# A change to a kernel

A Trainium2 kernel in raw Bass. Each change is traced through the code before it is run; then its result is given, and at the end why.

## The inputs

The reference program's inputs, by name, type and shape:

~~~text
x: float32 [16, 128, 128]
ctx_1024: float32 [16, 77, 128]
condB_pt: float32 [16]
condB_tau: float32 [16]
fside_BxS2_0: float32 [16, 77]
_lenS2: int32 [16]
L0_xcond_W_a: float32 [128, 128]
L0_xcond_W_c: float32 [128, 256]
L0_ffn_W1: float32 [8, 128, 512]
L0_ffn_b1: float32 [8, 512]
L0_ffn_W2: float32 [8, 512, 128]
L0_ffn_b2: float32 [8, 128]
L0_ffn_Wr: float32 [128, 8]
L0_ffn_br: float32 [8]
L0_ffn_gamma: float32 [128]
L0_ffn_beta: float32 [128]
L1_xcond_Wq: float32 [128, 128]
L1_xcond_bq: float32 [128]
L1_xcond_Wk: float32 [128, 128]
L1_xcond_bk: float32 [128]
L1_xcond_Wv: float32 [128, 128]
L1_xcond_bv: float32 [128]
L1_xcond_Wo: float32 [128, 128]
L1_xcond_bo: float32 [128]
L1_ffn_weight: float32 [128, 128]
L1_ffn_bias: float32 [128]
L2_xcond_Wq: float32 [128, 128]
L2_xcond_bq: float32 [128]
L2_xcond_Wk: float32 [128, 128]
L2_xcond_bk: float32 [128]
L2_xcond_Wv: float32 [128, 128]
L2_xcond_bv: float32 [128]
L2_xcond_Wo: float32 [128, 128]
L2_xcond_bo: float32 [128]
L2_ffn_W1: float32 [8, 128, 256]
L2_ffn_b1: float32 [8, 256]
L2_ffn_W3: float32 [8, 128, 256]
L2_ffn_b3: float32 [8, 256]
L2_ffn_W2: float32 [8, 256, 128]
L2_ffn_b2: float32 [8, 128]
L2_ffn_Wg: float32 [128, 8]
L2_ffn_bg: float32 [8]
L2_ffn_Wf: float32 [128, 128]
L2_ffn_bf: float32 [128]
L3_xcond_Wq: float32 [128, 128]
L3_xcond_bq: float32 [128]
L3_xcond_Wk: float32 [128, 128]
L3_xcond_bk: float32 [128]
L3_xcond_Wv: float32 [128, 128]
L3_xcond_bv: float32 [128]
L3_xcond_Wo: float32 [128, 128]
L3_xcond_bo: float32 [128]
L3_ffn_Wr: float32 [128, 4]
L3_ffn_br: float32 [4]
L3_ffn_We1: float32 [4, 128, 512]
L3_ffn_be1: float32 [4, 512]
L3_ffn_We2: float32 [4, 512, 128]
L3_ffn_be2: float32 [4, 128]
~~~

## The kernel

This version passes the check below. Parts that the changes do not touch are left out, as marked.

~~~python
from contextlib import ExitStack
import concourse.bass as bass
from concourse import mybir
F32 = mybir.dt.float32
BF16 = mybir.dt.bfloat16
I32 = mybir.dt.int32
U32 = mybir.dt.uint32
ACT = mybir.ActivationFunctionType
ALU = mybir.AluOpType
AX = mybir.AxisListType.X
NB = 16
T = 128
D = 128
S = 77
H = 16
DH = D // H
G = 4
NG = NB // G
Q4 = 4
# ... lines 20 to 36 left out
class Chain:
    def __init__(self, engine, semaphore, settled=None):
        self.engine, self.semaphore, self.settled = engine, semaphore, settled
        self.base, self.count, self.loop = 0, 0, None
    def link(self, instruction):
        self.count += 1
        instruction.then_inc(self.semaphore, 1)
        self.engine.wait_ge(self.semaphore, self.base + self.count)
    def settle(self, instruction):
        self.link(instruction)
        self.engine.sem_inc(self.settled, 1)
# ... lines 48 to 57 left out
def after(engine, semaphore, value):
    if not isinstance(value, int) or value > 0:
        engine.wait_ge(semaphore, value)
# ... lines 61 to 68 left out
def valid(n):
    return not isinstance(n, int) or 0 <= n < NB
def spread(ap, axis, n):
    shape = list(ap.shape)
    return ap.unsqueeze(axis).broadcast_to(shape[:axis] + [n] + shape[axis:])
# ... lines 74 to 96 left out
        self.scale, self.inverse = sb(name + "_scale", narrow), sb(name + "_inverse", narrow)
# ... lines 98 to 119 left out
def allocate(nc, ctx):
    r = Resident()
    def sb(name, shape, dt=F32):
        return ctx.enter_context(nc.sbuf_tensor(name, shape, dt))
    r.x = sb("x_res", [T, NB, D])
    r.ctx_rows = sb("ctx_rows", [S, NB, D])
    r.ctx_cols = sb("ctx_cols", [D, NB, S])
    r.ident = sb("ident", [128, 128])
    r.ones128 = sb("ones128", [16, 128])
    r.ones3 = sb("ones3", [128, 128], BF16)
    r.bias3 = sb("bias3", [128, NROWS, 128], BF16)
    r.head_mask = sb("head_mask", [D, H])
    r.tau = sb("tau", [128, NB])
# ... lines 133 to 162 left out
    r.banks = ctx.enter_context(nc.psum_tensor("banks", [128, 8, 512], F32))
    r.bank = [r.banks[:, i, :] for i in range(8)]
# ... lines 165 to 167 left out
def setup(nc, r, a, masks, raw):
    with ExitStack() as ctx:
        def sb(name, shape, dt=F32):
            return ctx.enter_context(nc.sbuf_tensor(name, shape, dt))
        def sem(name):
            return signal(ctx, nc.semaphore(name))
# ... lines 174 to 181 left out
        pool_order, dve_order = sem("pool_order0"), sem("dve_order0")
# ... lines 183 to 186 left out
        with nc.Block() as block:
# ... lines 188 to 208 left out
            def _(pool):
# ... lines 210 to 212 left out
                nc.gpsimd.sem_inc(idx_made, 1)
# ... lines 214 to 235 left out
                nc.gpsimd.tensor_tensor(masks.gauss[:, :, :], masks.gauss[:, :, :], masks.gauss[:, :, :], ALU.mult).then_inc(sq_made, 1)
# ... lines 237 to 263 left out
class Norm:
    def __init__(self, nc, ctx, name, n, r, buffers=1):
        self.nc, self.n, self.r, self.buffers = nc, n, r, buffers
        self.stats = ctx.enter_context(nc.sbuf_tensor(name + "_stats", [128, buffers, n, 6], F32))
        self.moments = ctx.enter_context(nc.sbuf_tensor(name + "_moments", [128, buffers, n, 2], F32))
        self.var_eps = ctx.enter_context(nc.sbuf_tensor(name + "_var_eps", [128, buffers, n], F32))
        self.rstd = ctx.enter_context(nc.sbuf_tensor(name + "_rstd", [128, buffers, n], F32))
        self.moments_ready = signal(ctx, nc.semaphore(name + "_moments_ready"))
        self.eps_added = signal(ctx, nc.semaphore(name + "_eps_added"))
        self.rstd_ready = signal(ctx, nc.semaphore(name + "_rstd_ready"))
# ... lines 274 to 280 left out
    def take_rstd(self, pool, p, i):
        pool.wait_ge(self.moments_ready, i + 1)
        self.nc.gpsimd.tensor_tensor(self.var_eps[:, p, :], self.moments[:, p, :, 1], self.r.eps[:, 0:self.n], ALU.add).then_inc(self.eps_added, 1)
        pool.wait_ge(self.eps_added, i + 1)
        self.nc.gpsimd.tensor_tensor(self.rstd[:, p, :], self.var_eps[:, p, :], self.r.half_exp[:, 0:self.n], ALU.pow).then_inc(self.rstd_ready, 1)
# ... lines 286 to 289 left out
class Masks:
    def __init__(self, nc, ctx):
        def sb(name, shape, dt=F32):
            return ctx.enter_context(nc.sbuf_tensor("mask_" + name, shape, dt))
# ... lines 294 to 297 left out
class Raw:
    def __init__(self, nc, ctx):
        def sb(name, shape, dt=F32):
            return ctx.enter_context(nc.sbuf_tensor("raw_" + name, shape, dt))
# ... lines 302 to 308 left out
def window_attention(nc, r, masks, raw, a):
    with ExitStack() as ctx:
        def sb(name, shape, dt=F32):
            return ctx.enter_context(nc.sbuf_tensor("wa_" + name, shape, dt))
        def two(name, shape):
            return [sb(f"{name}{p}", shape) for p in range(2)]
        def sem(name):
            return signal(ctx, nc.semaphore("wa_" + name))
        norm = Norm(nc, ctx, "wa_norm", G, r, buffers=2)
        xn, xnT = sb("xn", [T, G, D]), two("xnT", [D, G, T])
        keys = two("keys", [D, G, S])
        probs, pT = two("probs", [T, G, S]), sb("pT", [S, G, T])
        mx, total, rtotal = sb("mx", [T, G]), sb("total", [T, G]), sb("rtotal", [T, G])
        context, upd = sb("context", [D, G, T]), sb("upd", [T, G, D])
        order_s = sem("dve_order")
        xn_ready, front_psum, keys_ready, scores_psum = sem("xn_ready"), sem("front_psum"), sem("keys_ready"), sem("scores_psum")
        shifted, exp_ready, probs_ready = sem("shifted"), sem("exp_ready"), sem("probs_ready")
        pT_psum, pT_ready, context_psum, context_ready = sem("pT_psum"), sem("pT_ready"), sem("context_psum"), sem("context_ready")
        out_psum, tanh_ready, x_done = sem("out_psum"), sem("tanh_ready"), sem("x_done")
        rows_loaded, w_loaded, parts_made = sem("rows_loaded"), sem("w_loaded"), sem("parts_made")
        bias_stored, bias_loaded, pool_order_s = sem("bias_stored"), sem("bias_loaded"), sem("pool_order")
        b_xnT, b_keys, b_scores, b_pT, b_context = r.bank[0:5]
        b_out = r.bank[5:7]
        STEPS = range(-2, NG + 2)
# ... lines 333 to 336 left out
        with nc.Block() as block:
# ... lines 338 to 391 left out
            def _(dve):
                order = Chain(nc.vector, order_s, sem("settled"))
                link, v = order.link, nc.vector
                for t in STEPS:
                    n = t + 1
                    if group(n):
                        dve.wait_ge(norm.rstd_ready, n + 1)
                        after(dve, front_psum, n)
                        norm.apply(n % 2, [xn[:, k, :] for k in range(G)], [r.x[:, n * G + k, :] for k in range(G)]).then_inc(xn_ready, 1)
                    n = t
                    if group(n):
                        dve.wait_ge(scores_psum, n + 1)
# ... lines 404 to 406 left out
                        link(v.tensor_tensor(p[:, :, :], b_scores[:, 0:G * S].rearrange("p (g s) -> p g s", g=G), masks.keep[:, tiles(n), :], ALU.mult))
                        link(v.tensor_tensor(p[:, :, :], p[:, :, :], masks.neg[:, tiles(n), :], ALU.add))
                        link(v.tensor_reduce(mx[:, :], p[:, :, :], AX, ALU.max))
                        v.tensor_tensor(p[:, :, :], p[:, :, :], spread(mx[:, :], 2, S), ALU.subtract).then_inc(shifted, 1)
                    n = t - 2
                    if group(n):
                        dve.wait_ge(tanh_ready, n + 1)
                        v.tensor_tensor(r.x[:, tiles(n), :], r.x[:, tiles(n), :], upd[:, :, :], ALU.add).then_inc(x_done, 1)
                    n = t + 2
                    if group(n):
                        after(dve, xn_ready, n - 1)
                        norm.take_moments(order, n % 2, [r.x[:, n * G + k, :] for k in range(G)])
                    n = t
                    if group(n):
                        dve.wait_ge(exp_ready, n + 1)
                        after(dve, probs_ready, n)
                        p = probs[n % 2]
                        link(v.tensor_reduce(total[:, :], p[:, :, :], AX, ALU.add))
                        link(v.reciprocal(rtotal[:, :], total[:, :]))
                        link(v.tensor_tensor(p[:, :, :], p[:, :, :], masks.gauss[:, tiles(n), :], ALU.mult))
                        v.tensor_tensor(p[:, :, :], p[:, :, :], spread(rtotal[:, :], 2, S), ALU.mult).then_inc(probs_ready, 1)
                dve.wait_ge(x_done, NG)
            @block.scalar
            def _(act):
                s = nc.scalar
                for t in STEPS:
                    n = t - 1
                    if group(n):
                        act.wait_ge(pT_psum, n + 1)
                        after(act, context_psum, n)
                        s.activation(pT[:, :, :], b_pT[0:S, :], ACT.Copy).then_inc(pT_ready, 1)
                        act.wait_ge(context_psum, n + 1)
                        after(act, out_psum, n)
                        s.activation(context[:, :, :], b_context[:, :], ACT.Copy).then_inc(context_ready, 1)
                    n = t
                    if group(n):
                        act.wait_ge(shifted, n + 1)
                        s.activation(probs[n % 2][:, :, :], probs[n % 2][:, :, :], ACT.Exp).then_inc(exp_ready, 1)
                    n = t + 1
                    if group(n):
                        act.wait_ge(front_psum, n + 1)
                        after(act, out_psum, n - 2)
                        after(act, scores_psum, n - 1)
                        s.activation(xnT[n % 2][:, :, :], b_xnT[:, :], ACT.Copy)
                        s.activation(keys[n % 2][:, :, :], b_keys[:, 0:G * S], ACT.Copy).then_inc(keys_ready, 1)
                    n = t - 1
                    if group(n):
                        act.wait_ge(out_psum, n + 1)
                        after(act, x_done, n)
                        s.activation(upd[:, :, :], b_out[n % 2][:, :], ACT.Tanh).then_inc(tanh_ready, 1)
            @block.tensor
            def _(pe):
                m = nc.tensor
                for t in STEPS:
                    n = t - 1
                    if group(n):
                        pe.wait_ge(probs_ready, n + 1)
                        after(pe, pT_ready, n)
                        for k in range(G):
                            last = m.transpose(b_pT[0:S, T * k:T * k + T], probs[n % 2][:, k, :], r.ident[:, :])
                        last.then_inc(pT_psum, 1)
                    n = t
                    if group(n):
                        pe.wait_ge(keys_ready, n + 1)
                        after(pe, shifted, n)
                        for k in range(G):
                            last = m.matmul(b_scores[:, S * k:S * k + S], xnT[n % 2][:, k, :], keys[n % 2][:, k, :], start=True, stop=True)
                        last.then_inc(scores_psum, 1)
                    n = t - 1
                    if group(n):
                        pe.wait_ge(pT_ready, n + 1)
                        after(pe, context_ready, n)
                        for k in range(G):
                            last = m.matmul(b_context[:, T * k:T * k + T], r.ctx_rows[:, n * G + k, :], pT[:, k, :], start=True, stop=True)
                        last.then_inc(context_psum, 1)
                    n = t
                    if group(n):
                        after(pe, tanh_ready, n - 1)
                        for k in range(G):
                            m.matmul(b_out[n % 2][:, T * k:T * k + T], xnT[n % 2][:, k, :], r.WcT[:, 1, :],
                                     start=(k == 0), stop=False, skip_group_check=True)
                    n = t + 1
                    if group(n):
                        pe.wait_ge(xn_ready, n + 1)
                        after(pe, keys_ready, n)
                        for k in range(G):
                            m.transpose(b_xnT[:, T * k:T * k + T], xn[:, k, :], r.ident[:, :])
                        m.matmul(b_keys[:, 0:G * S], r.WaT[:, :], r.ctx_cols[:, tiles(n), :], start=True, stop=True).then_inc(front_psum, 1)
                    n = t - 1
                    if group(n):
                        pe.wait_ge(context_ready, n + 1)
                        for k in range(G):
                            last = m.matmul(b_out[n % 2][:, T * k:T * k + T], context[:, k, :], r.WcT[:, 0, :],
                                            start=False, stop=(k == G - 1), skip_group_check=True)
                        last.then_inc(out_psum, 1)
def attention(nc, r, L):
    with ExitStack() as ctx:
        def sb(name, shape, dt=F32):
            return ctx.enter_context(nc.sbuf_tensor(f"at{L}_" + name, shape, dt))
        def several(n, name, shape):
            return [sb(f"{name}{p}", shape) for p in range(n)]
        def sem(name):
# ... lines 509 to 540 stand in the diff
                p_ = nc.gpsimd
                for p in range(2):
                    last = p_.memset(v_wide[p][:, :], 0.0)
# ... lines 544 to 574 stand in the diff
                v = nc.vector
                order = Chain(nc.vector, order_s, sem("settled"))
                def moments(i):
                    after(dve, xn_ready, 4 * (i - 1))
                    norm.take_moments(order, i % 2, [r.x[:, n, :] for n in range(i * G, i * G + G)])
                for t in STEPS:
                    n = t
                    if valid(n):
                        dve.wait_ge(scores_psum, n + 1)
# ... lines 584 to 591 stand in the diff
                    n = t - 1
                    if valid(n):
# ... lines 594 to 613 stand in the diff
                def take_pT(n, k):
# ... lines 615 to 651 stand in the diff
                m_ = nc.tensor
# ... lines 653 to 665 stand in the diff
                    for k, (n0, n1) in enumerate(K_PARTS):
                        o = r.bank[k][:, 0:(n1 - n0) * S]
# ... lines 668 to 707 stand in the diff
                            m_.matmul(b_scores[:, g, SC], qT[n % 2][rows, :], k_wide[n % 2][rows, :, :], start=True, stop=False, skip_group_check=True)
                        for g in range(4):
                            rows = slice(32 * g, 32 * g + 3)
# ... lines 711 to 732 stand in the diff
            return ctx.enter_context(nc.sbuf_tensor("rf_" + name, shape, dt))
        def two(name, shape):
            return [sb(f"{name}{p}", shape) for p in range(2)]
        def sem(name):
            return signal(ctx, nc.semaphore("rf_" + name))
        E, K = 8, 2
        xn = sb("xn_all", [T, NB, D])
        w1 = two("w1_", [D, K, F0])
        norm = Norm(nc, ctx, "rf_norm", G, r, buffers=NG)
        means, mean_of = sb("means", [D, NB]), sb("mean_of", [T, 1])
        logits, p_all, best, which = sb("logits", [NB, E]), sb("p_all", [NB, E]), sb("best", [NB, E]), sb("which", [NB, E], U32)
        col1, col2 = sb("col1", [NB, 1]), sb("col2", [NB, 1])
        choice = sb("choice", [NB, 4])
        choice_diag = sb("choice_diag", [NB, NB, 4])
        route = sb("route", [128, NB, 4])
        expert = sb("expert", [128, NB, K], I32)
        onehot, picked = sb("onehot", [128, NB * K, E]), sb("picked", [128, NB * K, C0, E])
        b1 = sb("b1", [128, NB * K, C0])
        xc, xnT = two("xc", [T, D]), two("xnT", [D, T])
        hidden = [[sb(f"hidden{p}{k}", [128, C0, T]) for k in range(K)] for p in range(2)]
        y, part = two("y", [T, D]), sb("part", [T, D])
        norm2 = Norm(nc, ctx, "rf_norm2", 1, r, buffers=2)
        order_s, order2_s = sem("dve_order"), sem("dve_order2")
        xn_all_ready, means_psum, means_ready, logits_psum = sem("xn_all_ready"), sem("means_psum"), sem("means_ready"), sem("logits_psum")
        shifted, exps_ready, gap_ready, gap_exp_ready = sem("shifted"), sem("exps_ready"), sem("gap_ready"), sem("gap_exp_ready")
        diag_ready, route_psum, route_ready, b1_ready = sem("diag_ready"), sem("route_psum"), sem("route_ready"), sem("b1_ready")
        w1_ready = [sem(f"w1_ready{k}") for k in range(K)]
        xc_ready, xnT_psum, xnT_ready = sem("xc_ready"), sem("xnT_psum"), sem("xnT_ready")
        hidden_psum, hidden_ready, out_psum, y_ready, x_done = sem("hidden_psum"), sem("hidden_ready"), sem("out_psum"), sem("y_ready"), sem("x_done")
        z_ready = sem("z_ready")
        b_small, b_xnT, b_out = r.bank[0], r.bank[0], (r.bank[5], r.bank[6])
        b_hidden = [[r.bank[1], r.bank[2]], [r.bank[3], r.bank[4]]]
        FIRST, LO, HI, LAST = -2, 4, 14, NB
        weights_turned, weights_taken = sem("weights_turned"), sem("weights_taken")
        jobs = [[(raw.qkv[:, 3 * (L - 1) + i, :], r.turned[f"{n}{L}"][:, :]) for i, n in enumerate(("Wq", "Wk", "Wv"))]
                + [(raw.wo_perm[:, L - 1, :, :, :].rearrange("p j g e -> p (j g e)"), r.turned[f"Wo{L}"][:, :])] for L in (1, 2, 3)]
        b_jobs = r.bank[1:4]
        with nc.Block() as block:
            @block.gpsimd
            def _(pool):
                g_ = nc.gpsimd
                for i in range(NG):
                    norm.take_rstd(pool, i, i)
                pool.wait_ge(r.ffn0_loads, 16 * FFN0_LOADS)
                for e in range(8):
                    g_.tensor_copy(r.L2_Wg[:, e:e + 1], r.wg_nat[:, 7 - e:8 - e])
                    g_.tensor_copy(r.bg_rep[:, e:e + 1], r.bg_nat[:, 7 - e:8 - e])
                pool.wait_ge(route_ready, 2)
                def step(t, u):
                    n = t + 2
                    if valid(n):
                        chosen = pool.value_load(expert[0:1, n, 0:1], min_val=0, max_val=E - 1)
                        after(pool, xnT_psum, n - 1)
                        g_.tensor_copy(xc[u][:, :], xn[:, n, :]).then_inc(xc_ready, 1)
# ... lines 787 to 789 left out
                    if valid(n):
                        norm2.take_rstd(pool, 1 - u, n)
                sweep(pool, step, FIRST, LO, HI, LAST)
            @block.vector
            def _(dve):
                v = nc.vector
                order = Chain(nc.vector, order_s, sem("settled"))
                link = order.link
                link(v.memset(mean_of[:, :], 1.0 / T))
                def moments(i):
                    norm.take_moments(order, i, [r.x[:, n, :] for n in range(i * G, i * G + G)])
                moments(0)
                for i in range(NG):
                    if i + 1 < NG:
                        moments(i + 1)
                    tiles = range(i * G, i * G + G)
                    dve.wait_ge(norm.rstd_ready, i + 1)
                    norm.apply(i, [xn[:, n, :] for n in tiles], [r.x[:, n, :] for n in tiles]).then_inc(xn_all_ready, 1)
# ... lines 808 to 811 left out
                link(v.tensor_reduce(col1[:, :], logits[:, :], AX, ALU.max))
                v.tensor_scalar(logits[:, :], logits[:, :], col1[:, 0:1], None, ALU.subtract).then_inc(shifted, 1)
                dve.wait_ge(exps_ready, 1)
                link(v.tensor_reduce(col1[:, :], p_all[:, :], AX, ALU.add))
                link(v.reciprocal(col2[:, :], col1[:, :]))
                link(v.tensor_scalar(p_all[:, :], p_all[:, :], col2[:, 0:1], None, ALU.mult))
# ... lines 818 to 821 left out
                link(v.tensor_reduce(col1[:, :], choice[:, 0:K], AX, ALU.add))
                link(v.reciprocal(col2[:, :], col1[:, :]))
                link(v.tensor_scalar(choice[:, 0:K], choice[:, 0:K], col2[:, 0:1], None, ALU.mult))
                link(v.tensor_copy(choice[:, K:2 * K], which[:, 0:K]))
                v.tensor_tensor(choice_diag[:, :, :], spread(r.ident[0:NB, 0:NB], 2, 4), spread(choice[:, :], 1, NB), ALU.mult).then_inc(diag_ready, 1)
# ... lines 827 to 830 left out
                for k in range(K):
                    last = v.tensor_tensor(onehot[:, k:NB * K:K, :], spread(route[:, :, K + k], 2, E), spread(r.iota8[:, :], 1, NB), ALU.is_equal)
# ... lines 833 to 838 left out
                v.tensor_reduce(b1[:, :, :], picked[:, :, :, :], AX, ALU.add).then_inc(b1_ready, 1)
                order2 = Chain(nc.vector, order2_s, sem("settled2"))
                dve.wait_ge(r.ffn0_loads, 16 * FFN0_LOADS)
                def step(t, u):
# ... lines 843 to 859 left out
                    if valid(t):
# ... lines 861 to 864 left out
                        v.scalar_tensor_tensor(y[u][:, :], b_out[1][:, 0:D], route[:, t, 1:2], part[:, :], ALU.mult, ALU.add).then_inc(y_ready, 1)
# ... lines 866 to 869 left out
                    if valid(n):
                        dve.wait_ge(norm2.rstd_ready, n + 1)
                        order2.link(norm2.apply(p, [y[p][:, :]], [y[p][:, :]]))
                        order2.link(v.tensor_tensor(y[p][:, :], y[p][:, :], r.gamma[:, :], ALU.mult))
                        v.tensor_tensor(y[p][:, :], y[p][:, :], r.beta[:, :], ALU.add).then_inc(z_ready, 1)
                        dve.wait_ge(z_ready, n + 1)
                        v.tensor_tensor(r.x[:, n, :], r.x[:, n, :], y[p][:, :], ALU.add).then_inc(x_done, 1)
                sweep(dve, step, FIRST, LO, HI, LAST)
                dve.wait_ge(x_done, NB)
            @block.scalar
            def _(act):
# ... lines 881 to 886 left out
                act.wait_ge(shifted, 1)
# ... lines 888 to 891 left out
                def step(t, u):
                    n, p = t + 2, u
                    if valid(n):
                        act.wait_ge(xnT_psum, n + 1)
                        after(act, hidden_psum, K * (n - 1))
                        s.activation(xnT[p][:, :], b_xnT[:, 0:T], ACT.Copy).then_inc(xnT_ready, 1)
                    n, p = t + 1, (u + 1) % 2
                    if valid(n):
                        after(act, out_psum, n - 1)
                        for k in range(K):
                            act.wait_ge(hidden_psum, K * n + k + 1)
                            for c in range(C0):
                                last = s.activation(hidden[p][k][:, c, :], b_hidden[p][k][:, T * c:T * c + T], ACT.Gelu,
                                                    bias=b1[:, n * K + k, c:c + 1])
# ... lines 906 to 908 left out
            def _(pe):
# ... lines 910 to 922 left out
                m.matmul(b_small[0:NB, 0:E], r.ones3[:, 0:NB], r.bias3[:, ROW["L0_ffn_br"], 0:E], start=False, stop=True).then_inc(logits_psum, 1)
# ... lines 924 to 928 left out
                def step(t, u):
# ... lines 930 to 932 left out
                    if valid(n):
                        pe.wait_ge(xc_ready, n + 1)
                        after(pe, xnT_ready, n)
                        m.transpose(b_xnT[:, 0:T], xc[p][:, :], r.ident[:, :]).then_inc(xnT_psum, 1)
                    n, p = t + 1, (u + 1) % 2
                    if valid(n):
                        pe.wait_ge(xnT_ready, n + 1)
# ... lines 940 to 954 left out
def quantized_linear(nc, r):
    with ExitStack() as ctx:
        def sb(name, shape, dt=F32):
            return ctx.enter_context(nc.sbuf_tensor("ql_" + name, shape, dt))
        def sem(name):
            return signal(ctx, nc.semaphore("ql_" + name))
        NBL = D // MX_BLOCK
        norm = Norm(nc, ctx, "ql_norm", G, r, buffers=2)
# ... lines 963 to 966 left out
        order_s, pool_order_s = sem("dve_order"), sem("pool_order")
        wdT_psum, wdT_ready = sem("wdT_psum"), sem("wdT_ready")
        scales_ready, divided, rounded, off_ready, middles_found = sem("scales_ready"), sem("divided"), sem("rounded"), sem("off_ready"), sem("middles_found")
        xd_ready, xdT_psum, xdT_ready, y_psum, x_done = sem("xd_ready"), sem("xdT_psum"), sem("xdT_ready"), sem("y_psum"), sem("x_done")
        b_wd, b_xdT, b_y = r.bank[0:3]
        STEPS = range(-2, NG + 1)
        def group(n):
            return 0 <= n < NG
        with nc.Block() as block:
# ... lines 976 to 994 left out
            def _(dve):
                v = nc.vector
                order = Chain(nc.vector, order_s, sem("settled"))
                for t in STEPS:
                    n = t + 1
                    if group(n):
                        dve.wait_ge(norm.rstd_ready, n + 1)
# ... lines 1002 to 1017 left out
                    if group(n):
                        dve.wait_ge(y_psum, n + 1)
                        four = slice(n * G, n * G + G)
                        v.tensor_tensor(r.x[:, four, :], r.x[:, four, :], b_y[:, :].rearrange("p (g d) -> p g d", g=G), ALU.add).then_inc(x_done, 1)
                dve.wait_ge(x_done, NG)
            @block.scalar
            def _(act):
                s = nc.scalar
                act.wait_ge(wdT_psum, 1)
                s.activation(wdT[:, :], b_wd[:, 0:D], ACT.Copy).then_inc(wdT_ready, 1)
                for n in range(NG):
                    act.wait_ge(xdT_psum, n + 1)
                    after(act, y_psum, n)
                    s.activation(xdT[:, :, :], b_xdT[:, :], ACT.Copy).then_inc(xdT_ready, 1)
            @block.tensor
            def _(pe):
                m = nc.tensor
                m.transpose(b_wd[:, 0:D], wd, r.ident[:, :]).then_inc(wdT_psum, 1)
                pe.wait_ge(wdT_ready, 1)
                for n in range(NG):
# ... lines 1038 to 1046 left out
                    last.then_inc(y_psum, 1)
def gated_ffn(nc, r):
    with ExitStack() as ctx:
        def sb(name, shape, dt=F32):
            return ctx.enter_context(nc.sbuf_tensor("gf_" + name, shape, dt))
        def two(name, shape):
            return [sb(f"{name}{p}", shape) for p in range(2)]
        def sem(name):
            return signal(ctx, nc.semaphore("gf_" + name))
        E, C = 8, 2
        U = E * C
        norm = Norm(nc, ctx, "gf_norm", G, r)
        xn, xnT = sb("xn", [T, G, D]), sb("xnT", [D, G, T])
        logits, p_all, mx, total, rtotal = sb("logits", [T, G, E]), sb("p_all", [T, G, E]), sb("mx", [T, G]), sb("total", [T, G]), sb("rtotal", [T, G])
# ... lines 1061 to 1065 left out
        order_s = sem("dve_order")
        xn_ready, xnT_psum, xnT_ready, logits_psum, shifted, exps_ready = sem("xn_ready"), sem("xnT_psum"), sem("xnT_ready"), sem("logits_psum"), sem("shifted"), sem("exps_ready")
        h13_psum, h3_ready, u_ready, hidden_ready = sem("h13_psum"), sem("h3_ready"), sem("u_ready"), sem("hidden_ready")
        out_psum, mixed_in, mixedT_psum, mixedT_ready, y_psum, x_done = sem("out_psum"), sem("mixed_in"), sem("mixedT_psum"), sem("mixedT_ready"), sem("y_psum"), sem("x_done")
        b_h1, b_h3, b_out = r.bank[0:2], r.bank[2:4], r.bank[4:6]
        b_xnT, b_small = r.bank[6], r.bank[7]
        c1, _ = COL["L2_ffn_b1"]
        c3, _ = COL["L2_ffn_b3"]
        with nc.Block() as block:
# ... lines 1075 to 1079 left out
            def _(dve):
                v = nc.vector
                order = Chain(nc.vector, order_s, sem("settled"))
# ... lines 1083 to 1086 left out
                def front_norm(g):
                    dve.wait_ge(norm.rstd_ready, g + 1)
                    after(dve, xnT_psum, g)
                    norm.apply(0, [xn[:, k, :] for k in range(G)], [r.x[:, g * G + k, :] for k in range(G)]).then_inc(xn_ready, 1)
                def gates_shift(g):
# ... lines 1092 to 1094 left out
                    v.tensor_tensor(p_all[:, :, :], logits[:, :, :], spread(mx[:, :], 2, E), ALU.subtract).then_inc(shifted, 1)
# ... lines 1096 to 1115 left out
                def product(g, i):
                    dve.wait_ge(h3_ready, g * U + i + 1)
                    after(dve, hidden_ready, g * U + i - 1)
                    v.scalar_tensor_tensor(u_[i % 2][:, :], b_h1[i % 2][:, :], r.hid_cols[:, c1 + i:c1 + i + 1], h3[i % 2][:, :],
                                           ALU.add, ALU.mult).then_inc(u_ready, 1)
# ... lines 1121 to 1133 left out
                def join(g):
                    dve.wait_ge(y_psum, g + 1)
                    four = bass.ds(g * G, G)
                    v.tensor_tensor(r.x[:, four, :], r.x[:, four, :], b_out[0][:, :].rearrange("p (g d) -> p g d", g=G), ALU.add).then_inc(x_done, 1)
# ... lines 1138 to 1168 left out
                dve.wait_ge(x_done, NG)
            @block.scalar
            def _(act):
                s = nc.scalar
                def take_xnT(g):
                    act.wait_ge(xnT_psum, g + 1)
                    s.activation(xnT[:, :, :], b_xnT[:, :], ACT.Copy).then_inc(xnT_ready, 1)
                def take_mixedT(g):
                    act.wait_ge(mixedT_psum, g + 1)
                    after(act, y_psum, g)
                    s.activation(mixedT[:, :, :], b_xnT[:, :], ACT.Copy).then_inc(mixedT_ready, 1)
                def take_h3(g, i):
                    act.wait_ge(h13_psum, g * U + i + 1)
                    after(act, u_ready, g * U + i - 1)
                    s.activation(h3[i % 2][:, :], b_h3[i % 2][:, :], ACT.Identity, bias=r.hid_cols[:, c3 + i:c3 + i + 1]).then_inc(h3_ready, 1)
# ... lines 1184 to 1187 left out
                def group(g, first=False, last=False):
                    act.wait_ge(shifted, g + 1)
# ... lines 1190 to 1206 left out
            def _(pe):
                m = nc.tensor
                tokens = xnT[:, :, :].rearrange("p g t -> p (g t)")
                def turn_xn(g):
                    pe.wait_ge(xn_ready, g + 1)
# ... lines 1212 to 1214 left out
                    last.then_inc(xnT_psum, 1)
                def logit(g):
                    pe.wait_ge(xnT_ready, g + 1)
# ... lines 1218 to 1244 left out
                def final(g):
# ... lines 1246 to 1249 left out
                    last.then_inc(y_psum, 1)
# ... lines 1251 to 1272 left out
def switch_ffn(nc, r, out):
    with ExitStack() as ctx:
        def sb(name, shape, dt=F32):
            return ctx.enter_context(nc.sbuf_tensor("sf_" + name, shape, dt))
        def sem(name):
            return signal(ctx, nc.semaphore("sf_" + name))
        E, C = 4, C0
        U = E * C
        norm = Norm(nc, ctx, "sf_norm", G, r)
        xn, xnT = sb("xn", [T, G, D]), sb("xnT", [D, G, T])
# ... lines 1283 to 1285 left out
        order_s = sem("dve_order")
        xn_ready, xnT_psum, xnT_ready, logits_psum = sem("xn_ready"), sem("xnT_psum"), sem("xnT_ready"), sem("logits_psum")
        h_psum, hidden_ready, out_psum, x_in, stored = sem("h_psum"), sem("hidden_ready"), sem("out_psum"), sem("x_in"), sem("stored")
        b_h, b_out = r.bank[0:4], r.bank[4:6]
        b_xnT, b_small = r.bank[6], r.bank[7]
        c1, _ = COL["L3_ffn_be1"]
        with nc.Block() as block:
# ... lines 1293 to 1304 left out
            def _(dve):
                v = nc.vector
                order = Chain(nc.vector, order_s, sem("settled"))
# ... lines 1308 to 1312 left out
                def front_norm(g):
                    dve.wait_ge(norm.rstd_ready, g + 1)
                    after(dve, xnT_psum, g)
                    norm.apply(0, [xn[:, k, :] for k in range(G)], [r.x[:, g * G + k, :] for k in range(G)]).then_inc(xn_ready, 1)
                def choose(g):
# ... lines 1318 to 1327 left out
                    v.tensor_tensor(hit[:, :, :], spread(which_f[:, :], 2, E), spread(r.iota8[:, 0:E], 1, G), ALU.is_equal).then_inc(x_in, 1)
# ... lines 1329 to 1354 left out
            def _(act):
                s = nc.scalar
                def take_xnT(g):
                    act.wait_ge(xnT_psum, g + 1)
                    s.activation(xnT[:, :, :], b_xnT[:, :], ACT.Copy).then_inc(xnT_ready, 1)
                def group(g, last=False):
                    for i in range(U):
                        act.wait_ge(h_psum, g * U + i + 1)
                        after(act, out_psum, g * E + i // C - 1)
                        s.activation(hidden[i % (2 * C)][:, :], b_h[i % 4][:, :], ACT.Relu, bias=r.hid_cols[:, c1 + i:c1 + i + 1]).then_inc(hidden_ready, 1)
# ... lines 1365 to 1372 left out
            def _(pe):
                m = nc.tensor
                tokens = xnT[:, :, :].rearrange("p g t -> p (g t)")
                def turn_xn(g):
                    pe.wait_ge(xn_ready, g + 1)
# ... lines 1378 to 1380 left out
                    last.then_inc(xnT_psum, 1)
                def logit(g):
                    pe.wait_ge(xnT_ready, g + 1)
# ... lines 1384 to 1457 left out
~~~

## The check

Each version is built for the chip and then run in the instruction-level simulator with its race detector on. The run must end, and the outputs must be finite and agree with the reference within bounds. A version can fail by a data race, a semaphore race, a deadlock, NaN or inf, wrong values, a read of memory that it has not written, or a refusal by the build. The simulator fills memory that was never written with NaN and refuses most reads of bytes that still belong to an earlier tile. The race detector takes semaphore waits and drains, with what follows from them, as order. Queue order serves between TensorE's matmuls and transposes, except in the row-tile case below; on another engine it does not order a compute instruction's write after an earlier compute instruction's read, whatever the distance. It also counts as data races, when nothing orders them, two engines on one PSUM bank and 32-partition quadrant, reads included; two matmuls from different row tiles of one tiling mode into one bank and quadrant; and two Pool instructions in which different Q7 cores both read or both write the same 16 partitions, the cores being counted from each operand's start partition. A wait on an engine's compute instruction covers its earlier compute instructions. Most reads of SBUF or PSUM bytes last written under another tensor's name are refused, padding included.

## Change 1, to the kernel above

~~~diff
--- before.py
+++ after.py
@@ -509,32 +509,34 @@
             return signal(ctx, nc.semaphore(f"at{L}_" + name))
         Wq, Wk, Wv, Wo = (r.turned[f"{n}{L}"] for n in ("Wq", "Wk", "Wv", "Wo"))
         norm = Norm(nc, ctx, f"at{L}_norm", G, r, buffers=2)
-        kT, v_nat = sb("kT", [D, NB, S]), sb("v_nat", [S, NB, D])
+        kT, v_nat, tau_bq = sb("kT", [D, NB, S]), sb("v_nat", [S, NB, D]), sb("tau_bq", [D, NB])
         xn, xnT, qT = several(2, "xn", [T, D]), several(2, "xnT", [D, T]), several(2, "qT", [D, T])
         k_wide, v_wide = several(2, "k_wide", [D, Q4, S]), several(2, "v_wide", [S, 4 * (128 + DH)])
-        exps = several(3, "exps", [T, H, S])
+        EB = 4
+        exps = several(EB, "exps", [T, H, S])
         pT, heads = sb("pT", [S, H, T]), several(2, "heads", [128, T])
         mx, total, rtotal = sb("mx", [T, H]), sb("total", [T, H]), several(2, "rtotal", [T, H])
         b_scores = r.banks[:, 0:4, :]
-        b_pT, b_xnT, b_heads = r.bank[4:6], r.bank[6], r.bank[7]
+        b_pT, b_heads, b_front = r.bank[4:6], r.bank[6], r.bank[7]
         SC = slice(0, Q4 * S)
-        QT = slice(Q4 * S, Q4 * S + T)
-        HH, YY = slice(0, T), slice(T, T + D)
-        b_q = r.bank[0]
-        order_s, pool_order_s = sem("dve_order"), sem("pool_order")
+        XN, QT, YY = slice(0, T), slice(T, 2 * T), slice(2 * T, 3 * T)
+        b_tau_bq = r.bank[3][:, 0:NB]
+        order_s = sem("dve_order")
         k_psum, kT_ready, v_psum, v_ready, zeroed = sem("k_psum"), sem("kT_ready"), sem("v_psum"), sem("v_ready"), sem("zeroed")
-        xn_ready, xnT_psum, xnT_ready = sem("xn_ready"), sem("xnT_psum"), sem("xnT_ready")
-        q_psum, q_ready, k_wide_ready, v_wide_ready = sem("q_psum"), sem("q_ready"), sem("k_wide_ready"), sem("v_wide_ready")
+        xn_ready, front_psum, front_taken, x_done = sem("xn_ready"), sem("front_psum"), sem("front_taken"), sem("x_done")
+        k_wide_ready, v_wide_ready = sem("k_wide_ready"), sem("v_wide_ready")
         scores_psum, shifted, exps_ready = sem("scores_psum"), sem("shifted"), sem("exps_ready")
         rtotal_ready, probs_ready = sem("rtotal_ready"), sem("probs_ready")
         pT_psum, pT_ready, heads_psum, heads_ready = sem("pT_psum"), sem("pT_ready"), sem("heads_psum"), sem("heads_ready")
-        y_psum, x_done = sem("y_psum"), sem("x_done")
         scale = 1.0 / float(DH) ** 0.5
         K_PARTS = ((0, 6), (6, 12), (12, NB))
-        V_BANKS = (4, 5, 7, 4)
-        STEPS = range(-4, NB + 4)
+        V_BANKS = (4, 5, 6, 4)
+        FIRST = -5
+        STEPS = range(FIRST, NB + 5)
         def bias(row):
             return r.bias3[:, ROW[f"L{L}_xcond_{row}"], :]
+        def fronts(t):
+            return max(0, t + 4)
         with nc.Block() as block:
             @block.gpsimd
             def _(pool):
@@ -544,31 +546,31 @@
                 last.then_inc(zeroed, 1)
                 pool.wait_ge(zeroed, 1)
                 for t in STEPS:
-                    if (t + 4) % G == 0 and valid(t + 4):
-                        norm.take_rstd(pool, (t + 4) // G % 2, (t + 4) // G)
                     n = t - 1
                     if valid(n):
                         pool.wait_ge(rtotal_ready, n + 1)
-                        e = exps[n % 3][:, :, 0:S]
-                        p_.tensor_tensor(e, e, spread(rtotal[n % 2][:, :], 2, S), ALU.mult).then_inc(probs_ready, 1)
-                    n = t + 2
+                        e = exps[n % EB]
+                        p_.tensor_tensor(e[:, :, :], e[:, :, :], spread(rtotal[n % 2][:, :], 2, S), ALU.mult).then_inc(probs_ready, 1)
+                    n = t + 3
                     if valid(n):
                         pool.wait_ge(kT_ready, 1)
                         after(pool, scores_psum, n - 1)
                         p_.tensor_tensor(k_wide[n % 2][:, :, :], spread(kT[:, n, :], 1, Q4), spread(r.mask4[:, :], 2, S),
                                          ALU.mult).then_inc(k_wide_ready, 1)
-                    n = t - 1
+                    n = t - 2
                     if valid(n):
                         pool.wait_ge(v_ready, n // G + 1)
                         after(pool, heads_psum, n - 1)
                         blocks = v_wide[n % 2][:, :].rearrange("s (g w) -> s g w", g=4)[:, :, 0:128].rearrange("s g (j c) -> s g j c", j=4)
                         p_.tensor_copy(blocks[:, :, :, 0:DH], v_nat[:, n, :].rearrange("s (g j e) -> s g j e", g=4, j=4)).then_inc(v_wide_ready, 1)
-                    n = t + 4
-                    if valid(n):
-                        pool.wait_ge(norm.rstd_ready, n // G + 1)
-                        after(pool, xnT_psum, n - 1)
-                        i, k = n // G % 2, n % G
-                        p_.tensor_scalar(xn[n % 2][:, :], r.x[:, n, :], norm.moments[:, i, k, 0:1], norm.rstd[:, i, k:k + 1],
+                    n = t + 5
+                    if valid(n):
+                        i, k = n // G, n % G
+                        if k == 0:
+                            norm.take_rstd(pool, i % 2, i)
+                        pool.wait_ge(norm.rstd_ready, i + 1)
+                        after(pool, front_psum, fronts(n - 5))
+                        p_.tensor_scalar(xn[n % 2][:, :], r.x[:, n, :], norm.moments[:, i % 2, k, 0:1], norm.rstd[:, i % 2, k:k + 1],
                                          ALU.subtract, ALU.mult).then_inc(xn_ready, 1)
             @block.vector
             def _(dve):
@@ -584,8 +586,8 @@
                         scores = b_scores[:, :, SC].rearrange("p g (j s) -> p g j s", s=S)
                         mx4 = mx[:, :].rearrange("p (g j) -> p g j", g=4)
                         order.link(v.tensor_reduce(mx4, scores, AX, ALU.max))
-                        after(dve, pT_psum, 4 * (n - 2))
-                        e = exps[n % 3][:, :, 0:S].rearrange("p (g j) s -> p g j s", g=4)
+                        after(dve, pT_psum, 4 * (n - EB + 1))
+                        e = exps[n % EB][:, :, :].rearrange("p (g j) s -> p g j s", g=4)
                         for h in range(2):
                             two = slice(2 * h, 2 * h + 2)
                             v.tensor_tensor(e[:, two], scores[:, two], spread(mx4[:, two], 3, S), ALU.subtract).then_inc(shifted, 1)
@@ -594,20 +596,17 @@
                         dve.wait_ge(exps_ready, 2 * n + 2)
                         after(dve, probs_ready, n - 1)
                         after(dve, rtotal_ready, n)
-                        order.link(v.tensor_reduce(total[:, :], exps[n % 3][:, :, 0:S], AX, ALU.add))
+                        order.link(v.tensor_reduce(total[:, :], exps[n % EB][:, :, :], AX, ALU.add))
                         v.reciprocal(rtotal[n % 2][:, :], total[:, :]).then_inc(rtotal_ready, 1)
-                    if (t + 4) % G == 0 and valid(t + 4):
-                        moments((t + 4) // G)
-                    if t == -4:
+                    n = t + 5
+                    if valid(n) and n % G == 0:
+                        moments(n // G)
+                    if t == FIRST:
                         for k, (n0, n1) in enumerate(K_PARTS):
                             dve.wait_ge(k_psum, k + 1)
-                            last = v.tensor_copy(kT[:, n0:n1, :], r.bank[k][:, 0:(n1 - n0) * S].rearrange("p (n s) -> p n s", s=S))
-                        last.then_inc(kT_ready, 1)
-                    n = t + 2
-                    if valid(n):
-                        dve.wait_ge(q_psum, n + 1)
-                        after(dve, scores_psum, n - 1)
-                        v.tensor_scalar(qT[n % 2][:, :], b_q[:, QT], r.tau[:, n:n + 1], None, ALU.mult).then_inc(q_ready, 1)
+                            v.tensor_copy(kT[:, n0:n1, :], r.bank[k][:, 0:(n1 - n0) * S].rearrange("p (n s) -> p n s", s=S))
+                        dve.wait_ge(k_psum, 4)
+                        v.tensor_tensor(tau_bq[:, :], b_tau_bq, r.tau[:, :], ALU.mult).then_inc(kT_ready, 1)
             @block.scalar
             def _(act):
                 s = nc.scalar
@@ -615,37 +614,44 @@
                     act.wait_ge(pT_psum, 4 * n + k + 1)
                     s.activation(pT[:, Q4 * k:Q4 * k + Q4, :], b_pT[k % 2][0:S, :], ACT.Copy).then_inc(pT_ready, 1)
                 for t in STEPS:
-                    m = t - 2
+                    m = t - 3
                     if valid(m):
-                        after(act, heads_psum, m)
                         take_pT(m, 0)
                         take_pT(m, 1)
+                    n = t - 4
+                    if valid(n):
+                        act.wait_ge(heads_psum, n + 1)
+                        after(act, front_psum, fronts(n + 3))
+                        s.activation(heads[n % 2][:, :], b_heads[:, 0:T], ACT.Copy).then_inc(heads_ready, 1)
+                    if t >= -3:
+                        act.wait_ge(front_psum, fronts(t))
                     n = t + 3
                     if valid(n):
-                        act.wait_ge(xnT_psum, n + 1)
-                        after(act, q_psum, n - 1)
-                        s.activation(xnT[n % 2][:, :], b_xnT[:, 0:T], ACT.Copy).then_inc(xnT_ready, 1)
-                    n = t - 3
-                    if valid(n):
-                        act.wait_ge(y_psum, n + 1)
-                        s.activation(r.x[:, n, :], b_heads[:, YY], ACT.Copy).then_inc(x_done, 1)
+                        s.activation(xnT[n % 2][:, :], b_front[:, XN], ACT.Copy)
+                    n = t + 2
+                    if valid(n):
+                        act.wait_ge(kT_ready, 1)
+                        after(act, scores_psum, n - 1)
+                        s.activation(qT[n % 2][:, :], b_front[:, QT], ACT.Identity, scale=r.tau[:, n:n + 1], bias=tau_bq[:, n:n + 1])
+                    n = t - 5
+                    if valid(n):
+                        s.activation(r.x[:, n, :], b_front[:, YY], ACT.Copy).then_inc(x_done, 1)
+                    if t >= -3:
+                        act.sem_inc(front_taken, 1)
                     n = t
                     if valid(n):
                         for h in range(2):
                             act.wait_ge(shifted, 2 * n + h + 1)
-                            e = exps[n % 3][:, 8 * h:8 * h + 8, 0:S]
+                            e = exps[n % EB][:, 8 * h:8 * h + 8, :]
                             s.activation(e, e, ACT.Exp, scale=scale).then_inc(exps_ready, 1)
                     if valid(m):
                         take_pT(m, 2)
                         take_pT(m, 3)
-                        act.wait_ge(heads_psum, m + 1)
-                        after(act, y_psum, m - 1)
-                        s.activation(heads[m % 2][:, :], b_heads[:, HH], ACT.Copy).then_inc(heads_ready, 1)
-                    if t == -1:
-                        for i in range(4):
-                            act.wait_ge(v_psum, i + 1)
-                            s.activation(v_nat[:, G * i:G * i + G, :], r.bank[V_BANKS[i]][0:S, :].rearrange("s (n d) -> s n d", n=G),
-                                         ACT.Copy).then_inc(v_ready, 1)
+                    i = t + 3
+                    if 0 <= i < 4:
+                        act.wait_ge(v_psum, i + 1)
+                        s.activation(v_nat[:, G * i:G * i + G, :], r.bank[V_BANKS[i]][0:S, :].rearrange("s (n d) -> s n d", n=G),
+                                     ACT.Copy).then_inc(v_ready, 1)
                 act.wait_ge(x_done, NB)
             @block.tensor
             def _(pe):
@@ -653,13 +659,13 @@
                 def turn(n, k):
                     after(pe, pT_ready, 4 * n + k - 1)
                     for i in range(Q4):
-                        last = m_.transpose(b_pT[k % 2][0:S, T * i:T * i + T], exps[n % 3][:, Q4 * k + i, 0:S], r.ident[:, :])
+                        last = m_.transpose(b_pT[k % 2][0:S, T * i:T * i + T], exps[n % EB][:, Q4 * k + i, :], r.ident[:, :])
                     last.then_inc(pT_psum, 1)
                 def weigh(n, k):
                     pe.wait_ge(pT_ready, 4 * n + k + 1)
                     for j in range(4):
                         at = 128 * k + 32 * j
-                        last = m_.matmul(b_heads[32 * j:32 * j + 32, HH], v_wide[n % 2][:, at:at + 32], pT[:, Q4 * k + j, :],
+                        last = m_.matmul(b_heads[32 * j:32 * j + 32, 0:T], v_wide[n % 2][:, at:at + 32], pT[:, Q4 * k + j, :],
                                          start=(k == 0), stop=(k == 3), skip_group_check=True)
                     return last
                 def keys():
@@ -668,40 +674,50 @@
                         m_.matmul(o, Wk[:, :], r.ctx_cols[:, n0:n1, :], start=True, stop=False)
                         ones = spread(r.ones3[:, 0:S], 1, n1 - n0)
                         m_.matmul(o, bias("bk"), ones, start=False, stop=True).then_inc(k_psum, 1)
+                    m_.matmul(b_tau_bq, bias("bq"), r.ones3[:, 0:NB], start=True, stop=True).then_inc(k_psum, 1)
                 def values(i):
-                    after(pe, v_ready, i - 2 if i == 3 else 0)
+                    if i == 3:
+                        pe.wait_ge(v_ready, 1)
+                    o = r.bank[V_BANKS[i]][0:S, :]
+                    m_.matmul(o, r.ones3[:, 0:S], spread(bias("bv"), 1, G), start=True, stop=False, skip_group_check=True)
                     for k in range(G):
-                        o = r.bank[V_BANKS[i]][0:S, D * k:D * k + D]
-                        m_.matmul(o, r.ctx_cols[:, G * i + k, :], Wv[:, :], start=(k == 0), stop=False, skip_group_check=True)
-                        last = m_.matmul(o, r.ones3[:, 0:S], bias("bv"), start=False, stop=(k == G - 1), skip_group_check=True)
+                        last = m_.matmul(o[:, D * k:D * k + D], r.ctx_cols[:, G * i + k, :], Wv[:, :], start=False, stop=(k == G - 1), skip_group_check=True)
                     last.then_inc(v_psum, 1)
                 keys()
                 for t in STEPS:
-                    m = t - 2
+                    m = t - 3
                     if valid(m):
                         pe.wait_ge(probs_ready, m + 1)
+                        if m == 0:
+                            pe.wait_ge(v_ready, 4)
                         turn(m, 0)
                         turn(m, 1)
-                    n = t + 3
-                    if valid(n):
-                        pe.wait_ge(xn_ready, n + 1)
-                        after(pe, xnT_ready, n)
-                        m_.transpose(b_xnT[:, 0:T], xn[n % 2][:, :], r.ident[:, :]).then_inc(xnT_psum, 1)
-                    n = t - 3
-                    if valid(n):
-                        pe.wait_ge(heads_ready, n + 1)
-                        m_.matmul(b_heads[:, YY], heads[n % 2][:, :], Wo[:, :], start=True, stop=False, skip_group_check=True)
-                        m_.matmul(b_heads[:, YY], r.ones3[:, :], bias("bo"), start=False, stop=False, skip_group_check=True)
-                        m_.matmul(b_heads[:, YY], r.ident[:, :], r.x[:, n, :], start=False, stop=True, skip_group_check=True).then_inc(y_psum, 1)
-                    if valid(m):
-                        pe.wait_ge(v_wide_ready, m + 1)
-                        after(pe, x_done, m)
-                        weigh(m, 0)
-                        weigh(m, 1)
+                    n = t - 4
+                    if valid(n):
+                        weigh(n, 2)
+                        weigh(n, 3).then_inc(heads_psum, 1)
+                    if t >= -3:
+                        after(pe, front_taken, fronts(t) - 1)
+                        n = t + 3
+                        if valid(n):
+                            pe.wait_ge(xn_ready, n + 1)
+                            last = m_.transpose(b_front[:, XN], xn[n % 2][:, :], r.ident[:, :])
+                        n = t + 2
+                        if valid(n):
+                            last = m_.matmul(b_front[:, QT], Wq[:, :], xnT[n % 2][:, :], start=True, stop=True, skip_group_check=True)
+                        n = t - 5
+                        if valid(n):
+                            pe.wait_ge(heads_ready, n + 1)
+                            m_.matmul(b_front[:, YY], heads[n % 2][:, :], Wo[:, :], start=True, stop=False, skip_group_check=True)
+                            m_.matmul(b_front[:, YY], r.ones3[:, :], bias("bo"), start=False, stop=False, skip_group_check=True)
+                            last = m_.matmul(b_front[:, YY], r.ident[:, :], r.x[:, n, :], start=False, stop=True, skip_group_check=True)
+                        last.then_inc(front_psum, 1)
                     n = t + 1
                     if valid(n):
-                        pe.wait_ge(q_ready, n + 1)
+                        after(pe, front_taken, fronts(n - 2))
                         pe.wait_ge(k_wide_ready, n + 1)
+                        if n == 0:
+                            pe.wait_ge(kT_ready, 1)
                         after(pe, shifted, 2 * n)
                         for g in range(4):
                             rows = slice(32 * g, 32 * g + 32)
@@ -711,22 +727,17 @@
                             last = m_.matmul(b_scores[:, g, SC], r.ones_rows[rows, :], spread(r.delta3[rows, n, :], 1, Q4),
                                              start=False, stop=True, skip_group_check=True)
                         last.then_inc(scores_psum, 1)
-                    n = t + 2
-                    if valid(n):
-                        pe.wait_ge(xnT_ready, n + 1)
-                        if n == 0:
-                            pe.wait_ge(kT_ready, 1)
-                        after(pe, shifted, 2 * (n - 1))
-                        m_.matmul(b_q[:, QT], Wq[:, :], xnT[n % 2][:, :], start=(n == 0), stop=False, skip_group_check=True)
-                        m_.matmul(b_q[:, QT], bias("bq"), r.ones3[:, :], start=False, stop=True, skip_group_check=True).then_inc(q_psum, 1)
-                    if t == -1:
-                        for i in range(4):
-                            values(i)
                     if valid(m):
                         turn(m, 2)
                         turn(m, 3)
-                        weigh(m, 2)
-                        weigh(m, 3).then_inc(heads_psum, 1)
+                        if m > 0:
+                            pe.wait_ge(heads_ready, m)
+                        pe.wait_ge(v_wide_ready, m + 1)
+                        weigh(m, 0)
+                        weigh(m, 1)
+                    i = t + 3
+                    if 0 <= i < 4:
+                        values(i)
 def routed_ffn(nc, r, raw):
     with ExitStack() as ctx:
         def sb(name, shape, dt=F32):
~~~

### Trace

1. Inventory, in diff order.
   - Allocation: adds `tau_bq` [D,NB] and a fourth `exps` buffer. `b_heads` becomes bank 6 and `b_front` bank 7 (XN 0:128, QT 128:256, YY 256:384). `b_tau_bq` is bank 3 columns 0:16, and `front_psum`/`front_taken` replace six semaphores. V_BANKS is (4,5,6,4) and STEPS is -5..20.
   - Pool: probs on `exps[n % 4]`, k_wide at t+3, v_wide at t-2, xn and rstd at t+5.
   - Vector: shift guard `4 * (n - EB + 1)`, moments at t+5, `tau_bq` made after the key copies; the q scaling is removed.
   - Scalar: heads copy at t-4, a combined read of `b_front`, `act.sem_inc(front_taken, 1)`, one value group per step.
   - Tensor: `tau_bq` matmul, bias-first values, combined front, weigh split over two steps.

2. Key start-up. `keys()` increments `k_psum` four times, the last for bank 3. Vector waits for 1, 2, 3, then 4, and writes `tau_bq = b_tau_bq * r.tau`. Its output is [128,16] and it has one PSUM operand, so it is legal. `kT_ready` rides on this last instruction and covers the copies. Scores for n=0 wait for `kT_ready` before overwriting banks 0..3, so that start closes. ACT also waits for it before reading `tau_bq`. Algebraically, `tau*q + tau*bq` equals the old value.

3. Do values misuse a bank? i=0..3 run at t=-3..0 in banks 4,5,6,4. The bias matmul has 4×128=512 columns, one bank, with `start=True`; the later ones add with `start=False`. i=3 waits for `v_ready` 1, so bank 4 is free. `turn(0,0)` waits for `v_ready` 4, so banks 4, 5 and 6 are all consumed before their new users.

4. Does four-deep `exps` collide? At n=4, slot 0, Vector waits for `pT_psum` 4, which is all four turns of tile 0. At n=15 it waits for 48, tiles through 11, and slot 3's old tile is 11. Turn k=3 of tile n-4 is issued at step n-1 after scores n, and the `pT_ready` it needs does not depend on tile n's shift. No cycle there.

5. pT and heads. `weigh(m,0)` and `weigh(m,1)` run at the end of step m+3, and `weigh(m,2)` and `weigh(m,3)` in step m+4 after `turn(m+1,0)` and `turn(m+1,1)`. ACT overwrites pT[0:8] only after those turns, which follow the earlier weigh 0 and 1 on TensorE. pT[8:16] is overwritten after turns 2 and 3, which follow weigh 2 and 3. Bank 6 is restarted only after `heads_ready` m. For `heads[n % 2]`, `front_psum` fronts(n+3) is the step that read tile n-2. These close.

6. Pool. At t=-5 xn tile 0 is made and at t=-4 tile 1. At t=-3 tile 2 waits for `front_psum` 1, the transpose of tile 0. At a middle step t=3, n=8 starts group 2: Vector first waits for `xn_ready` 4, so moments slot 0 is free, and `moments_ready` carries that order to the rstd write. k_wide n waits for scores n-2; v_wide n waits for heads n-2. The last xn is tile 15 at t=10.

7. Counts. `fronts(-3)=1`, `fronts(0)=4`, `fronts(20)=24`; steps -3..20 are 24 increments on each side. TensorE waits for `front_taken` t+3 before step t. Scores n=0 at t=-1 wait for `fronts(-2)=2`, the step in which ACT issues qT tile 0. The last step has only YY of tile 15, so `last` is always defined. Numerically nothing deadlocks.

8. PSUM bits in bank 7: the transpose, the single QT matmul with `start=True`, and three YY matmuls opened with `start=True`. No group is open while another starts, so clearing bits loses no partial sum.

9. What does `front_taken` prove? ACT at t=-3 runs `s.activation(xnT[n % 2][:, :], b_front[:, XN], ACT.Copy)`, with no increment, then the stand-alone `act.sem_inc(front_taken, 1)`. No wait or drain stands between them. Is that increment a completion signal? The Trainium skill's PSUM page says sequencer-only instructions, semaphore ops among them, wait only for earlier engine instructions to be dispatched. It requires the increment on the producing instruction or on a drain. The visible `Chain.settle` waits on the instruction's own semaphore before its stand-alone increment; here that wait is missing.

10. Following it: at t=-2 TensorE passes `after(pe, front_taken, 1)`. It writes `b_front[:, XN]` while ACT may still read that bank on all four quadrants. It then reads `xnT[0]` in the QT matmul while ACT may still be writing it. No other wait covers either access: `xn_ready` comes from Pool, and `v_psum` is TensorE's own signal. The old code put `xnT_ready` on the activation itself.

11. Can later steps hide it? At t=0, ACT issues xnT tile 3 and qT tile 2, then the bare increment; of ACT's signals, scores n=2 at t=1 wait only for `front_taken` fronts(0)=4. From t=5 the r.x activation carries `x_done`, but TensorE never waits for it. ACT FIFO order does not make a sequencer increment follow completion. The counter-case is a detector that gives `sem_inc` the completion of ACT's earlier instructions, under the rule that a wait covers earlier ones; the printed lines do not show that.

12. Remaining points. `scale` and `bias` are [128,1] fp32 operands, which ScalarE accepts. `exps` grows by 16×77×4=4928 bytes per partition and `tau_bq` by 64; the total cannot be formed from the printed lines.

13. Weighing: counts, buffer reuse, PSUM groups and the deadlock search all close. The open fault is the bare `act.sem_inc(front_taken, 1)`, met first at t=-2 on bank 7 and `xnT[0]`. The forecast is a data race, with the detector's treatment of `sem_inc` as the main uncertainty.

Verdict before the run: it fails with a data race (chance of passing: 40 in 100).

### Result

The version failed with a data race.

~~~text
PsumBankConflict: PSUM bank conflict (core 0): PE WRITE(banks) and the earlier Activation READ(banks) both use PSUM bank 7, partitions 0-31, and nothing orders them: the earlier instruction is Activation instruction #206 and engine PE is only synchronized with Activation instructions through #205.
Prior Instruction I-3085 : ACT Activation wait:S[at1_front_psum]>=1 out=[dt.float32@at1_xnT0_set:[[128, 128], [1, 128]]] in=[dt.float32@banks_set+3584:[[4096, 128], [1, 128]], 0, 1, 0] func=ActivationFunctionType.Copy 
Current Instruction I-3477 :  PE Matmult wait:S[at1_xn_ready]>=2 out=[dt.float32@banks_set+3584:[[4096, 128], [1, 128]]] in=[dt.float32@ident_set:[[128, 128], [1, 128]], dt.float32@at1_xn1_set:[[128, 128], [1, 128]]] start_tensor_calc=True stop_tensor_calc=True is_transpose=True tile_size=(128, 128) tile_position=(0, 0) 
~~~

## Trying a fix

Step 9 found it: Activation #206, I-3085, is the uncounted `xnT[0]` copy reading bank 7, and I-3477 is TensorE's next transpose there. The bare `act.sem_inc(front_taken, 1)` proves only #205. Each step's final activation must carry `front_taken`; the closing wait can use that count too.

~~~diff
--- before.py
+++ after.py
@@ -524,5 +524,5 @@
         order_s = sem("dve_order")
         k_psum, kT_ready, v_psum, v_ready, zeroed = sem("k_psum"), sem("kT_ready"), sem("v_psum"), sem("v_ready"), sem("zeroed")
-        xn_ready, front_psum, front_taken, x_done = sem("xn_ready"), sem("front_psum"), sem("front_taken"), sem("x_done")
+        xn_ready, front_psum, front_taken = sem("xn_ready"), sem("front_psum"), sem("front_taken")
         k_wide_ready, v_wide_ready = sem("k_wide_ready"), sem("v_wide_ready")
         scores_psum, shifted, exps_ready = sem("scores_psum"), sem("shifted"), sem("exps_ready")
@@ -628,15 +628,15 @@
                     n = t + 3
                     if valid(n):
-                        s.activation(xnT[n % 2][:, :], b_front[:, XN], ACT.Copy)
+                        last = s.activation(xnT[n % 2][:, :], b_front[:, XN], ACT.Copy)
                     n = t + 2
                     if valid(n):
                         act.wait_ge(kT_ready, 1)
                         after(act, scores_psum, n - 1)
-                        s.activation(qT[n % 2][:, :], b_front[:, QT], ACT.Identity, scale=r.tau[:, n:n + 1], bias=tau_bq[:, n:n + 1])
+                        last = s.activation(qT[n % 2][:, :], b_front[:, QT], ACT.Identity, scale=r.tau[:, n:n + 1], bias=tau_bq[:, n:n + 1])
                     n = t - 5
                     if valid(n):
-                        s.activation(r.x[:, n, :], b_front[:, YY], ACT.Copy).then_inc(x_done, 1)
+                        last = s.activation(r.x[:, n, :], b_front[:, YY], ACT.Copy)
                     if t >= -3:
-                        act.sem_inc(front_taken, 1)
+                        last.then_inc(front_taken, 1)
                     n = t
                     if valid(n):
@@ -653,5 +653,5 @@
                         s.activation(v_nat[:, G * i:G * i + G, :], r.bank[V_BANKS[i]][0:S, :].rearrange("s (n d) -> s n d", n=G),
                                      ACT.Copy).then_inc(v_ready, 1)
-                act.wait_ge(x_done, NB)
+                act.wait_ge(front_taken, fronts(NB + 4))
             @block.tensor
             def _(pe):
~~~

The counted activation covers the earlier bank 7 reads and the `xnT` and `qT` writes of its step. Steps -3 to 20 each contain at least one such activation, so there are 24 distinct increments, and the closing wait asks for `fronts(20)`, also 24. No wait moves, so no new cycle arises. The first race may have hidden another one or a numerical error, but the recounted guards for `pT`, `heads`, `exps` and the banks close. Chance of passing: 87 in 100.

The patched version passed the check.

The pass confirms that a counted `front_taken` cures the race and that no second fault shows; the patched version was not run on a chip. It gives up only the separate `x_done` count. "proves only #205" misreads the message: #206 is this block's first activation, so #205's order predates the increment. "must carry" is too strong: waiting on the activation's own semaphore before `sem_inc`, as in `Chain.settle`, would also do.

## Why change 1 failed

The deciding rule is the one that step 9 takes from the Trainium skill's PSUM page: an increment by the sequencer shows dispatch; one attached to the engine instruction, or to a drain, shows completion. Before the change `xnT_ready`, `q_ready` and `x_done` each rode on the instruction that read the bank.

A chip could be harmed: nothing holds the transpose back while the copy reads, and that page reports a ScalarE read against a TensorE write on one bank and quadrant as `PSUM_COLLISION` with wrong data. Not run on a chip.

The trace in hindsight. The forecast was right. Steps 9 and 10 decided it and hold. Step 7's counts hold too: 24 increments a side, `fronts(0)=4`, `fronts(20)=24`; the patched version ends on that same 24. Step 11 left open a detector that credits `sem_inc` with completion; the message settles that it does not. Step 10's second hazard, the QT matmul reading `xnT[0]`, has the same missing order though no message names it; the patched version closes it with the same increment. Step 12's growth, 4928 plus 64 bytes, is right, and the build accepted it. Step 1 miscounts: `front_psum` and `front_taken` replace five semaphores; the sixth one dropped, `pool_order_s`, had no use in the old block. Step 6 rests in part on left-out lines: the body of `take_moments`, where `moments_ready` is likely raised, is not printed.

To carry over. When several increments attached to instructions are merged into one stand-alone `sem_inc`, check that the engine first waits for the completion of the work being announced; otherwise the increment must sit on the last of those instructions, on a later compute instruction of that engine, or on a drain after them.
